# A change to a kernel

A Trainium2 kernel in raw Bass. Each change is traced through the code before it is run; then its result is given, and at the end why.

## The inputs

From the reference program:

~~~python
kernel_name = 'mk_gnn_resnorm_d1_gnn_r8_71a1ea'
~~~

The reference program's inputs, by name, type and shape:

~~~text
x: float32 [12500, 16]
src: int32 [400000]
dst: int32 [400000]
edge_attr_13: float32 [400000, 13]
L0_gnn_fnet_w1: float32 [13, 32]
L0_gnn_fnet_b1: float32 [32]
L0_gnn_fnet_w2: float32 [32, 256]
L0_gnn_fnet_b2: float32 [256]
L0_gnn_gru_w_ih: float32 [48, 16]
L0_gnn_gru_w_hh: float32 [48, 16]
L0_gnn_gru_b_ih: float32 [48]
L0_gnn_gru_b_hh: float32 [48]
~~~

## The kernel

This version passes the check below. Parts that the changes do not touch are left out, as marked.

~~~python
from contextlib import ExitStack
import concourse.bass as bass
from concourse import mybir
P = 128
BANK = 512
F32 = mybir.dt.float32
I32 = mybir.dt.int32
U32 = mybir.dt.uint32
ALU = mybir.AluOpType
ACT = mybir.ActivationFunctionType
AX_X = mybir.AxisListType.X
WIN = 12
SPAN = 160
XWIN = 64
TPB = 16
BPS = 4
TPS = TPB * BPS
HT = 8
HPB = TPB // HT
HPS = TPS // HT
QT = 4
QPB = TPB // QT
QPS = TPS // QT
TQ = TPB // 2
META = 16
QUADS = 4
QS = 32
CNT = 32
LN_EPS = 1e-5
BY_PE = (2, 1, 2, 1, 2, 1, 2, 1)
BY_POOL = tuple(HT - n for n in BY_PE)
TG = sum(BY_PE)
AR = 25
KB = 4
I16 = mybir.dt.int16
def pe_tiles(k):
    first = sum(BY_PE[:k])
    return range(first, first + BY_PE[k])
def gnn_program(nc, x, x_t, src_tiles, src_pe_rows, src_pe_cols, dst_rows, dst_tiles, ef_t, w1_diag, w2_io, w2_oi,
                ih_t, hh_t, gate_b, out):
    N, C = x.shape
    NSUP = dst_rows.shape[0]
    SE = TPS * P
    EFR = ef_t.shape[1]
    HA = w2_oi.shape[0]
    HID = HA - 1
    WC = C * C
    CA = C + 1
    EDGE_TILES = 3125
    NBLK = NSUP * BPS
    NT = NSUP * TPS
    PAIRS = NSUP // 2
    PROWS = XWIN + HA
    GROUP = TQ * WIN
    Q = N // QUADS
    KP = N // (KB * AR)
    RP = 125
    RJ = Q // RP
    ROUNDS = 2
    JW = BANK // P
    STEPS = [(RP * j, RP * min(JW, RJ - j), j, min(JW, RJ - j)) for j in range(0, RJ, JW)]
    GW = RP * JW
    NS = len(STEPS)
    assert KP * KB * AR == N and KP <= P
    assert NSUP % 2 == 1 and NSUP <= P and N % QUADS == 0 and Q % RP == 0 and C == 16
    assert (NSUP - 1) * TPS < EDGE_TILES <= NT and HA == 33
    def real_tiles(s, b, half):
        if not isinstance(s, int) or s < NSUP - 1:
            return HT
        return max(0, min(HT, EDGE_TILES - (s * TPS + b * TPB + half * HT)))
    def ring(rnd, i, par):
        whole = rnd * NSUP + par
        return whole % 2, i + (whole // 2 + 1)
    def pool_tiles(s, b, half):
        if isinstance(s, int) and s == 0:
            return HT
        return min(BY_POOL[b * HPB + half], real_tiles(s, b, half))
    def landed(rnd, i, par, b, half):
        buf, use = ring(rnd, i, par)
        usual = BY_POOL[b * HPB + half]
        more = 0
        for r in range(rnd + 1):
            first_buf, _ = ring(r, 0, 0)
            last_buf, _ = ring(r, PAIRS, 0)
            if first_buf == buf:
                more += pool_tiles(0, b, half) - usual
            if last_buf == buf and (r < rnd or isinstance(i, int) and 2 * i + par == NSUP - 1):
                more += pool_tiles(NSUP - 1, b, half) - usual
        return use * (16 * usual) + 16 * more
    def keys_use(rnd, i, par):
        buf, use = ring(rnd, i, par)
        return use - sum(ring(r, 0, 0)[0] == buf for r in range(rnd + 1))
    def pe_count(rnd, s, n):
        return (rnd * (NSUP - 1) + s - 1) * TG + n
    table2 = nc.dram_tensor("h_rows", [N, C], F32, kind="Internal").ap()
    meta_d = nc.dram_tensor("meta_d", [NSUP, META], I32, kind="Internal").ap()
    base_d = nc.dram_tensor("base_d", [NSUP, TPS], F32, kind="Internal").ap()
    low_d = nc.dram_tensor("low_d", [NSUP, BPS], F32, kind="Internal").ap()
    key_d = nc.dram_tensor("key_d", [NSUP, TG * P], I16, kind="Internal").ap()
    shift_d = nc.dram_tensor("shift_d", [TQ, NSUP, 2 * BPS], F32, kind="Internal").ap()
    with ExitStack() as ctx:
        def sb(name, shape, dt=F32):
            return ctx.enter_context(nc.sbuf_tensor(name, shape, dt))
        def ps(name, shape):
            return ctx.enter_context(nc.psum_tensor(name, shape, F32))
        def sem(name):
            return ctx.enter_context(nc.semaphore(name))
# ... lines 108 to 130 left out
        ef = sb("ef", [EFR, 2, HPS, P])
        h_sb = sb("h_sb", [P, 2, TPS, HA])
        xg = sb("xg", [P, 2, TPS, CA])
        rel = sb("rel", [P, NT])
        fan = sb("fan", [P, 2, HT, CA, WIN])
        pev = sb("pev", [P, CA, BPS * TQ, WIN])
        agg_sb = sb("agg_sb", [P, 2, GROUP])
        agg_t = sb("agg_t", [GROUP, 2 * BPS, CNT + C])
        slot_of = sb("slot_of", [GROUP, NSUP * 2 * BPS])
# ... lines 140 to 152 left out
        table = sb("table", [P, KB, AR * C])
        keys = sb("keys", [P, 2, TG * P], I16)
        at_pe = sb("at_pe", [P, NSUP * TG])
        src_hot = sb("src_hot", [P, 2, KB, P])
        at_hot = sb("at_hot", [P, TG, AR])
        picked = sb("picked", [P, 2, C, AR])
# ... lines 159 to 161 left out
        off_b = acc_all[:, 0:NT]
        out_b = acc_all[:, NT:2 * NT]
        dst_sb = inv_all[:].bitcast(I32)
        spare = pev[:].rearrange("p a b c -> p (a b c)")
        xrows = table[:].rearrange("p k w -> p (k w)")[0:RP, 0:QUADS * RJ * C].rearrange(
            "p (q j c) -> p q j c", q=QUADS, j=RJ)
        src_row, whole_row, key_row = (spare[0:NSUP, m * TG * P:(m + 1) * TG * P] for m in range(3))
        fan_all = fan[:].rearrange("p k a b c -> p (k a b c)")
        src_col, whole_col, key_col = (fan_all[:, m * NSUP * TG:(m + 1) * NSUP * TG] for m in range(3))
        key_out = src_row.bitcast(I16)[:, 0:TG * P]
        r_q, z_q, t_q, n_q = (spare[:, m * 2 * GW:(m + 1) * 2 * GW].rearrange("p (k w) -> p k w", k=2)
# ... lines 173 to 180 left out
        ps_g = [ps_all[:, b * BANK:b * BANK + AR * C] for b in (3, 6)]
# ... lines 182 to 188 left out
        I_N, R, Z, H_N = range(4)
        def ps_window(b):
            return ps_all[:, 5 * BANK + (b % 2) * SPAN:5 * BANK + (b % 2 + 1) * SPAN]
# ... lines 192 to 204 left out
        s_ef = [sem(f"s_ef{k}") for k in range(2)]
# ... lines 206 to 214 left out
        s_g = sem("s_g")
        s_picked = sem("s_picked")
        s_xg_pe = sem("s_xg_pe")
        s_h = sem("s_h")
        s_relu = sem("s_relu")
        s_hot = sem("s_hot")
        s_fan = sem("s_fan")
        s_p = sem("s_p")
        s_pev = sem("s_pev")
        s_agg = sem("s_agg")
# ... lines 225 to 255 left out
        NET_LOADS = 4
        GRU_LOADS = 4 * QUADS
        FILLED_NET, FILLED_GRU, FILLED_PSUM = 1, 2, 3
        def node_rows(table, c):
            off, w, _, jn = STEPS[c]
            return table.rearrange("(q n) c -> q n c", q=QUADS)[:, off:off + w, :].rearrange(
                "q (p j) c -> p q (j c)", j=jn)
        def step_rows(t, c):
            _, _, j, jn = STEPS[c]
            return t[:, :, j:j + jn, :]
        def step_bank(c):
            jn = STEPS[c][3]
            lo = TR_BANK0 + (c % 2) * BANK
            return ps_all[0:RP, lo:lo + jn * P].rearrange(
                "p (j q c) -> p q j c", q=QUADS, c=QS)[:, :, :, C:2 * C]
        block = ctx.enter_context(nc.Block())
        def for_supers(eng, emit):
            emit(0, 0)
            emit(0, 1)
            with eng.Fori(1, PAIRS) as i:
                emit(i, 0)
                emit(i, 1)
            emit(PAIRS, 0)
        def is_first(i, par):
            return isinstance(i, int) and i == 0 and par == 0
        def is_last(i):
            return isinstance(i, int) and i == PAIRS
        def wait_pos(eng, s, value):
            if not (isinstance(value, int) and value <= 0):
                eng.wait_ge(s, value)
        @block.sync
        def _(sp):
            for rnd in range(ROUNDS):
                def emit(i, par, rnd=rnd):
                    sup = 2 * i + par
                    done = rnd * NSUP + sup - 1
                    buf, _ = ring(rnd, i, par)
                    wait_pos(sp, s_super, done)
                    sp.dma_start(idx[:, buf, :], src_tiles[bass.ds(sup * P, P), :]).then_inc(s_idx[buf], 16)
                    wait_pos(sp, s_h, done * HPS)
                    sp.dma_start(ef[:, buf], ef_t[bass.ds(sup, 1)].rearrange("a r k e -> r (a k) e")).then_inc(
                        s_ef[buf], 16)
                    if is_first(i, par) and rnd == 0:
                        sp.dma_start(src_row.bitcast(I32), src_pe_rows).then_inc(s_src, 16)
                        sp.dma_start(src_col.bitcast(I32), src_pe_cols).then_inc(s_src, 16)
                        sp.dma_start(table[0:KP].rearrange("p k w -> p (k w)"),
                                     x.rearrange("(p n) c -> p (n c)", p=KP)).then_inc(s_node, 16)
                        sp.wait_ge(s_key, 1)
                        sp.dma_start(key_d, key_out).then_inc(s_key_d, 16)
                        sp.wait_ge(s_key_d, 16)
                    if not is_last(i):
                        sp.dma_start(keys[:, 1 - buf, :],
                                     key_d[bass.ds(sup + 1, 1), :].to_broadcast([P, TG * P])).then_inc(
                                         s_keys[1 - buf], 16)
                    if is_first(i, par) and rnd > 0:
                        sp.wait_ge(s_g, rnd * (NSUP - 1) * TG)
                        sp.wait_ge(s_table, 16 * NS * rnd)
                        sp.dma_start(table[0:KP].rearrange("p k w -> p (k w)"),
                                     table2.rearrange("(p n) c -> p (n c)", p=KP)).then_inc(s_node, 16)
                for_supers(sp, emit)
            sp.wait_ge(s_g, ROUNDS * (NSUP - 1) * TG)
            for c in range(NS):
                sp.dma_start(step_rows(xrows, c), node_rows(x, c)).then_inc(s_xrows, 16)
            sp.wait_ge(s_y, 1)
            for c in range(NS):
                sp.dma_start(node_rows(out, c), step_rows(rows, c)).then_inc(s_out, 16)
            sp.wait_ge(s_out, 16 * NS)
            sp.wait_ge(s_table, 16 * NS * (ROUNDS - 1))
        @block.gpsimd
        def _(pool):
# ... lines 326 to 335 left out
            for rnd in range(ROUNDS):
# ... lines 337 to 339 left out
                def emit(i, par, rnd=rnd, rows_of=rows_of):
                    sup = 2 * i + par
                    buf, use = ring(rnd, i, par)
                    pool.wait_ge(s_idx[buf], 16 * use)
                    wait_pos(pool, s_super, rnd * NSUP + sup - 1)
                    pool.nop(nofuse=True)
                    for b in range(BPS):
                        for half in range(HPB):
                            for t in range(pool_tiles(sup, b, half)):
                                at = b * TPB + half * HT + t
                                pool.indirect_dma_start(
                                    out=xg[:, buf, at, 0:C], out_offset=None, in_=rows_of,
# ... lines 352 to 355 left out
                if rnd < ROUNDS - 1:
                    for c, (off, w, _, _) in enumerate(STEPS):
                        pool.wait_ge(s_norm, NS * rnd + c + 1)
                        nodes = acc[:, 0:N].rearrange("a (q n) -> a q n", q=QUADS)[:, :, off:off + w]
                        pool.memset(nodes, 0.0).then_inc(s_zero, 1)
                    pool.memset(acc[:, N:N + SPAN], 0.0).then_inc(s_zero, 1)
        @block.scalar
        def _(act):
# ... lines 364 to 367 left out
            for j in range(2):
                act.dma_start(w2s[j * XWIN:j * XWIN + HA, :, j * C:(j + 1) * C], w2_io).then_inc(s_net, 16)
            act.dma_start(w2_sb[:], w2_oi).then_inc(s_net, 16)
            act.dma_start(dst_sb, dst_tiles).then_inc(s_dst, 16)
            act.wait_ge(s_iota, 1)
            for t in range(1, TQ):
                act.dma_start(lane[t * WIN:(t + 1) * WIN, :], lane[0:WIN, :]).then_inc(s_lane, 16)
            act.wait_ge(s_tab, 11)
            act.dma_start(base_d, lo_hi[:, 0, :]).then_inc(s_meta_w, 16)
# ... lines 377 to 380 left out
            act.dma_start(base_b, base_d.rearrange("s t -> (s t)").unsqueeze(0)
                          .to_broadcast([P, NT])).then_inc(s_meta, 16)
            act.dma_start(low_b[:], low_d.rearrange("s t -> (s t)").unsqueeze(0)
                          .to_broadcast([P, NBLK])).then_inc(s_meta, 16)
            act.dma_start(meta[:], meta_d.rearrange("s m -> (s m)").unsqueeze(0)).then_inc(s_meta, 16)
            for t in range(TQ):
                act.dma_start(slot_of[t * WIN:(t + 1) * WIN, :],
                              shift_d[t].rearrange("s g -> (s g)").unsqueeze(0)
                              .to_broadcast([WIN, NSUP * 2 * BPS])).then_inc(s_slot, 16)
            act.wait_ge(s_fill, FILLED_GRU)
            for q in range(QUADS):
# ... lines 392 to 397 left out
            def relu(sup, buf, k):
                act.wait_ge(s_h, sup * HPS + k + 1)
                act.activation(h_sb[:, buf, k * HT:(k + 1) * HT, :].rearrange("p t k -> p (t k)"),
                               ps_h[:, 0:HT * HA], ACT.Relu).then_inc(s_relu, 1)
            def keep_products(rnd, quad, b, k):
                ci = CA if rnd == 0 else C
                act.wait_ge(s_p, quad + 1)
                bank = ps_p[k % 2][0:PROWS, 0:2 * CA * WIN].rearrange(
                    "p (u i n) -> p u i n", u=2, i=CA)[:, :, 0:ci, :]
                at = b * TQ + 2 * k
                act.copy(pev[0:PROWS, 0:ci, at:at + 2, :].rearrange("p i u n -> p u i n"),
                         bank).then_inc(s_pev, 1)
            def keep_agg(rnd, sup):
                kinds = 2 if rnd == 0 else 1
                act.wait_ge(s_agg, sup + 1)
                act.copy(agg_sb[:, 0:kinds, :].rearrange("p k g -> p (k g)"),
                         ps_agg[:, 0:kinds * GROUP]).then_inc(s_agg_sb, 1)
            def keep_turned(rnd, sup):
                kinds = 2 if rnd == 0 else 1
                act.wait_ge(s_turn, sup + 1)
                act.copy(agg_t[:].rearrange("p g (a k c) -> p g a k c", a=3, k=1)[:, :, 0:2 * kinds - 1:2, 0, :],
                         ps_agg[0:GROUP, 2 * GROUP:2 * GROUP + kinds * P].rearrange(
                             "p (k g c) -> p g k c", k=kinds, c=C)).then_inc(s_agg_t, 1)
            def pack(rnd, c):
                off, w, _, _ = STEPS[c]
                if rnd == 0:
                    for q in range(0, QUADS, 2):
                        last = act.copy(inv_q[QS * q:QS * q + C, off:off + w],
                                        acc[CNT:CNT + C, q * Q + off:q * Q + off + w])
                    last.then_inc(s_cnt, 1)
                for q in range(QUADS):
                    last = act.copy(mh[QS * q:QS * q + C, off:off + w],
                                    acc[0:C, q * Q + off:q * Q + off + w])
                last.then_inc(s_pack, 1)
            def to_rows(rnd, c):
                k = rnd * NS + c + 1
                act.wait_ge(s_tr, k)
                act.copy(step_rows(rows, c), step_bank(c)).then_inc(s_rows, 1)
                act.wait_ge(s_rows, k)
                act.dma_start(node_rows(table2, c), step_rows(rows, c)).then_inc(s_table, 16)
# ... lines 438 to 440 left out
            for rnd in range(ROUNDS):
                def emit(i, par, rnd=rnd):
                    sup = rnd * NSUP + 2 * i + par
                    buf, _ = ring(rnd, i, par)
                    for b in range(BPS):
                        if b == 0 and not is_first(i, par):
                            keep_agg(rnd, sup - 1)
                        for half in range(HPB):
                            for k in range(half * QPB // HPB, (half + 1) * QPB // HPB):
                                keep_products(rnd, sup * QPS + b * QPB + k, b, k)
                            if b == 1 and half == 1 and not is_first(i, par):
                                keep_turned(rnd, sup - 1)
                            if not (is_last(i) and rnd == ROUNDS - 1):
                                if b == 0 and half == 0:
                                    wait_pos(act, s_super, sup)
                                relu(sup + 1, 1 - buf, b * HPB + half)
                for_supers(act, emit)
                keep_agg(rnd, rnd * NSUP + NSUP - 1)
                keep_turned(rnd, rnd * NSUP + NSUP - 1)
# ... lines 460 to 486 left out
        def _(pe):
            pe.wait_ge(s_net, 16 * NET_LOADS)
            def hidden(rnd, i, par, sup, k):
                buf, use = ring(rnd, i, par)
                if k == 0:
                    pe.wait_ge(s_ef[buf], 16 * use)
                wait_pos(pe, s_relu, sup * HPS + k)
                pe.matmul(ps_h[:, 0:HT * HA], ef[:, buf, k, :], w1_sb[:],
                          start=True, stop=True).then_inc(s_h, 1)
            def gather_rows(rnd, s, k):
                for n in pe_tiles(k):
                    count = pe_count(rnd, s, n)
                    pe.wait_ge(s_src_hot, count + 1)
                    wait_pos(pe, s_picked, count - 1)
                    for kb in range(KB):
                        last = pe.matmul(ps_g[n % 2], src_hot[0:KP, n % 2, kb, :], table[0:KP, kb, :],
                                         start=(kb == 0), stop=(kb == KB - 1))
                    last.then_inc(s_g, 1)
            def products(rnd, sup, buf, b, half):
                cols = (CA if rnd == 0 else C) * WIN
                pe.wait_ge(s_fan, sup * HPS + b * HPB + half + 1)
                for k in range(half * QPB // HPB, (half + 1) * QPB // HPB):
                    quad = sup * QPS + b * QPB + k
                    wait_pos(pe, s_pev, quad - 1)
                    for u in range(2):
                        for j in range(2):
                            t = 2 * j + u
                            last = pe.matmul(
                                ps_p[k % 2][j * XWIN:j * XWIN + HA, u * CA * WIN:u * CA * WIN + cols],
                                h_sb[:, buf, b * TPB + k * QT + t, :],
                                fan[:, k // 2, (k % 2) * QT + t].rearrange("p i n -> p (i n)")[:, 0:cols],
                                start=True, stop=True)
                    last.then_inc(s_p, 1)
            def aggregate(rnd, sup):
                pe.wait_ge(s_pev, (sup + 1) * QPS)
                pe.wait_ge(s_super, sup + 1)
                for i in range(C):
                    for b in range(BPS):
                        last = pe.matmul(ps_agg[b * 2 * C:(b + 1) * 2 * C, 0:GROUP], w2s[0:PROWS, i, :],
                                         pev[0:PROWS, i, b * TQ:(b + 1) * TQ, :].rearrange("p t n -> p (t n)"),
                                         start=(i == 0), stop=(i == C - 1))
                if rnd == 0:
                    for b in range(BPS):
                        last = pe.matmul(ps_agg[b * 2 * C:(b + 1) * 2 * C, GROUP:2 * GROUP], pick[0:PROWS, :],
                                         pev[0:PROWS, C, b * TQ:(b + 1) * TQ, :].rearrange("p t n -> p (t n)"),
                                         start=True, stop=True)
                last.then_inc(s_agg, 1)
            def turn(rnd, sup):
                pe.wait_ge(s_agg_sb, sup + 1)
                for kind in range(2 if rnd == 0 else 1):
                    lo = 2 * GROUP + kind * P
                    last = pe.matmul(ps_agg[0:GROUP, lo:lo + P], agg_sb[:, kind, :], ident[:],
                                     start=True, stop=True)
                last.then_inc(s_turn, 1)
            def scatter(rnd, sup, pair):
                rows_out = CNT + C if rnd == 0 else C
                if pair == 0:
                    pe.wait_ge(s_agg_t, sup + 1)
                    pe.wait_ge(s_place, sup + 1)
                wait_pos(pe, s_add, sup * BPS + 2 * pair)
                for b in (2 * pair, 2 * pair + 1):
                    for j in range(2):
                        last = pe.matmul(ps_window(b)[0:rows_out, :], agg_t[:, 2 * b + j, 0:rows_out],
                                         place[:, 2 * b + j, :], start=(j == 0), stop=(j == 1))
                last.then_inc(s_sc, 1)
            for k in range(HPS):
                hidden(0, 0, 0, 0, k)
# ... lines 554 to 560 left out
            for rnd in range(ROUNDS):
                if rnd > 0:
                    pe.wait_ge(s_rows, NS * rnd)
                def emit(i, par, rnd=rnd):
                    s = 2 * i + par
                    sup = rnd * NSUP + s
                    buf, _ = ring(rnd, i, par)
                    pe.wait_ge(s_relu, (sup + 1) * HPS)
                    for b in range(BPS):
                        if b == 0 and not is_first(i, par):
                            aggregate(rnd, sup - 1)
                        for half in range(HPB):
# ... lines 573 to 577 left out
                            if b == 2 and half == 1 and not is_first(i, par):
                                scatter(rnd, sup - 1, 0)
                            if not is_last(i):
                                hidden(rnd, i + par, 1 - par, sup + 1, b * HPB + half)
                                if is_first(i, par) and b == 0 and half == 0:
                                    pe.wait_ge(s_node, 16 * (rnd + 1))
                                gather_rows(rnd, s + 1, b * HPB + half)
                            elif rnd < ROUNDS - 1:
                                hidden(rnd + 1, 0, 0, sup + 1, b * HPB + half)
                    more = pe.value_load(meta[0:1, bass.ds(s * META + 2 * BPS, 1)],
                                         min_val=0, max_val=N // XWIN + 1)
                    with pe.If(more > 0):
# ... lines 590 to 609 left out
                scatter(rnd, rnd * NSUP + NSUP - 1, 0)
                scatter(rnd, rnd * NSUP + NSUP - 1, 1)
                pe.wait_ge(s_gru, 16 * GRU_LOADS)
                if rnd < ROUNDS - 1:
                    pe.wait_ge(s_relu, (rnd + 1) * NSUP * HPS + HPS)
                pe.wait_ge(s_agg_t, (rnd + 1) * NSUP)
                def transposes(c):
                    off, w, _, jn = STEPS[c]
                    pe.wait_ge(s_new, rnd * NS + c + 1)
                    if c >= 2:
                        pe.wait_ge(s_rows, rnd * NS + c - 1)
                    for j in range(jn):
                        col = TR_BANK0 + (c % 2) * BANK + j * P
                        nodes = mh[:, off:off + w].rearrange("c (p j) -> c j p", j=jn)[:, j, :]
                        last = pe.matmul(ps_all[0:RP, col:col + P], nodes, ident[:], start=True, stop=True)
                    last.then_inc(s_tr, 1)
                for c, (off, w, _, _) in enumerate(STEPS):
                    k = rnd * NS + c
# ... lines 628 to 630 left out
                    def gate(g, lo, both=mh[:, off:off + w], w=w):
                        return pe.matmul(ps_all[:, lo:lo + w], gate_w[:, g, :], both, start=True, stop=True)
# ... lines 633 to 642 left out
        def _(dve):
            links = [0]
            def link(ins):
                links[0] += 1
                ins.then_inc(s_link, 1)
                dve.wait_ge(s_link, links[0])
# ... lines 649 to 665 left out
            def key_of(key, src, whole):
                link(dve.tensor_scalar(whole.bitcast(I32), src.bitcast(I32), 0.5, 1.0 / AR, ALU.add, ALU.mult))
                link(dve.tensor_scalar(key, whole.bitcast(I32), float(AR), None, ALU.mult))
                link(dve.tensor_tensor(whole, src.bitcast(I32), key, ALU.subtract))
                link(dve.tensor_scalar(whole, whole, 0.0, float(AR), ALU.is_lt, ALU.mult))
                link(dve.tensor_tensor(key, key, whole, ALU.subtract))
            key_of(key_row, src_row, whole_row)
            dve.tensor_copy(key_out, key_row).then_inc(s_key, 1)
            key_of(key_col, src_col, whole_col)
            dve.tensor_tensor(at_pe[:], src_col.bitcast(I32), key_col, ALU.subtract)
            dve.wait_ge(s_dst, 32)
            by_tile = dst_nat[0:NSUP, :].rearrange("s (t e) -> s t e", t=TPS)
            dve.tensor_reduce(lo_hi[:, 0, :], by_tile, AX_X, ALU.min).then_inc(s_tab, 1)
            dve.tensor_reduce(lo_hi[:, 1, :], by_tile, AX_X, ALU.max).then_inc(s_tab, 1)
            dve.wait_ge(s_tab, 2)
            dve.tensor_reduce(low[:], lo_hi[:, 0, :].rearrange("s (b t) -> s b t", b=BPS),
                              AX_X, ALU.min).then_inc(s_tab, 1)
            dve.wait_ge(s_tab, 3)
            low_t = low[:].unsqueeze(2).to_broadcast([NSUP, BPS, TPB])
            def by_block(t):
                return t.rearrange("s (b t) -> s b t", b=BPS)
# ... lines 687 to 706 left out
            dve.wait_ge(s_tab, 9)
            dve.tensor_reduce(meta_w[:, BPS:2 * BPS], by_block(far_i[:]), AX_X, ALU.max).then_inc(s_tab, 1)
            dve.wait_ge(s_tab, 10)
            dve.tensor_reduce(meta_w[:, 2 * BPS:2 * BPS + 1], meta_w[:, BPS:2 * BPS], AX_X, ALU.max)
            dve.drain().then_inc(s_tab, 1)
            dve.wait_ge(s_meta, 48)
            def in_tiles(t):
                return t.rearrange("p (b t) -> p b t", t=TPB)
# ... lines 715 to 724 left out
            dve.memset(inv_all[:], 1.0)
            dve.wait_ge(s_slot, 16 * TQ)
            dve.wait_ge(s_lane, 16 * (TQ - 1))
            link(dve.tensor_scalar(slot_of[:], slot_of[:], lane[:, 0:1], None, ALU.add))
            dve.drain()
# ... lines 730 to 738 left out
            def one_hot(s, b, half):
                col = s * TPS + (b * TPB + half * HT)
                dve.tensor_tensor(hot[:, half], near,
                                  rel[:, bass.ds(col, HT)].unsqueeze(2).to_broadcast([P, HT, WIN]),
                                  ALU.is_equal).then_inc(s_hot, 1)
            def spread(rnd, i, par, sup, b, half):
                buf, _ = ring(rnd, i, par)
                at = b * TPB + half * HT
                ci = CA if rnd == 0 else C
                dve.wait_ge(s_hot, sup * HPS + b * HPB + half + 1)
                wait_pos(dve, s_p, sup * QPS + (b * HPB + half - 1) * (QPB // HPB))
                dve.wait_ge(s_xg[buf][b][half], landed(rnd, i, par, b, half))
                if not is_first(i, par):
                    dve.wait_ge(s_xg_pe, pe_count(rnd, 2 * i + par, sum(BY_PE[:b * HPB + half + 1])))
                dve.tensor_tensor(fan[:, half, :, 0:ci, :],
                                  xg[:, buf, at:at + HT, 0:ci].unsqueeze(3).to_broadcast([P, HT, ci, WIN]),
                                  hot[:, half].unsqueeze(2).to_broadcast([P, HT, ci, WIN]),
                                  ALU.mult).then_inc(s_fan, 1)
            def rows_hot(rnd, s):
                wait_pos(dve, s_picked, pe_count(rnd, s, 0))
                dve.tensor_tensor(at_hot[:], iota_ps[:, 0:AR].unsqueeze(1).to_broadcast([P, TG, AR]),
                                  at_pe[:, bass.ds(s * TG, TG)].unsqueeze(2).to_broadcast([P, TG, AR]),
                                  ALU.is_equal).then_inc(s_at_hot, 1)
            def src_hots(rnd, i, par, s, k):
                buf, use = ring(rnd, i, par)
                if k == 0:
                    dve.wait_ge(s_keys[buf], 16 * keys_use(rnd, i, par))
                for n in pe_tiles(k):
                    dve.tensor_tensor(src_hot[:, n % 2],
                                      keys[:, buf, n * P:(n + 1) * P].unsqueeze(1).to_broadcast([P, KB, P]),
                                      iota_key.unsqueeze(2).to_broadcast([P, KB, P]),
                                      ALU.is_equal).then_inc(s_src_hot, 1)
            def pick_rows(rnd, s, k):
                if k == 0:
                    dve.wait_ge(s_at_hot, rnd * (NSUP - 1) + s)
                for n in pe_tiles(k):
                    dve.wait_ge(s_g, pe_count(rnd, s, n) + 1)
                    wait_pos(dve, s_xg_pe, pe_count(rnd, s, n) - 1)
                    dve.tensor_tensor(picked[:, n % 2], ps_g[n % 2].rearrange("p (a c) -> p c a", a=AR),
                                      at_hot[:, n].unsqueeze(1).to_broadcast([P, C, AR]),
                                      ALU.mult).then_inc(s_picked, 1)
            def keep_rows(rnd, s, buf, k):
                for n in pe_tiles(k):
                    at = k * HT + BY_POOL[k] + n - sum(BY_PE[:k])
                    dve.wait_ge(s_picked, pe_count(rnd, s, n) + 1)
                    dve.tensor_reduce(xg[:, buf, at, 0:C], picked[:, n % 2], AX_X, ALU.add).then_inc(s_xg_pe, 1)
            def places(s, sup):
                wait_pos(dve, s_sc, 2 * sup)
                dve.tensor_tensor(place[:], iota_ps[0:GROUP].unsqueeze(1).to_broadcast([GROUP, 2 * BPS, SPAN]),
                                  slot_of[:, bass.ds(s * 2 * BPS, 2 * BPS)].unsqueeze(2).to_broadcast(
                                      [GROUP, 2 * BPS, SPAN]),
                                  ALU.is_equal).then_inc(s_place, 1)
            def add_windows(rnd, s, sup, pair):
                rows_out = CNT + C if rnd == 0 else C
                for b in (2 * pair, 2 * pair + 1):
                    start = dve.value_load(meta[0:1, bass.ds(s * META + b, 1)], min_val=0, max_val=N)
                    if b % 2 == 0:
                        dve.wait_ge(s_sc, 2 * sup + pair + 1)
                    wait_pos(dve, s_add, sup * BPS + b)
                    window = acc[0:rows_out, bass.ds(start, SPAN)]
                    dve.tensor_tensor(window, window, ps_window(b)[0:rows_out, :], ALU.add).then_inc(s_add, 1)
            for rnd in range(ROUNDS):
                if rnd > 0:
                    dve.wait_ge(s_zero, (NS + 1) * rnd)
                one_hot(0, 0, 0)
                def emit(i, par, rnd=rnd):
# ... lines 805 to 807 left out
                    for b in range(BPS):
                        for half in range(HPB):
# ... lines 810 to 816 left out
                                one_hot(s + 1, 0, 0)
                            if k > 0:
                                if not is_last(i):
                                    pick_rows(rnd, s + 1, k - 1)
                            elif not is_first(i, par):
                                pick_rows(rnd, s, HPS - 1)
                            if not is_last(i):
                                if k == 0:
                                    rows_hot(rnd, s + 1)
                                src_hots(rnd, i + par, 1 - par, s + 1, k)
                            if k > 0:
                                if not is_last(i):
                                    keep_rows(rnd, s + 1, 1 - buf, k - 1)
                            elif not is_first(i, par):
                                keep_rows(rnd, s, buf, HPS - 1)
                            if not is_first(i, par):
                                if b == 1 and half == 0:
                                    places(s - 1, sup - 1)
                                if b == 3:
                                    add_windows(rnd, s - 1, sup - 1, half)
                    more = dve.value_load(meta[0:1, bass.ds(s * META + 2 * BPS, 1)],
                                          min_val=0, max_val=N // XWIN + 1)
                    with dve.If(more > 0):
                        dve.wait_ge(s_relu, (sup + 1) * HPS)
                        dve.memset(rel_x[:], 0.0)
                        dve.drain()
                        with dve.Fori(0, BPS) as b:
# ... lines 844 to 900 left out
                def before_n(c):
                    w = STEPS[c][1]
                    r, t = r_q[:, c % 2, 0:w], t_q[:, c % 2, 0:w]
                    dve.wait_ge(s_rz, rnd * NS + c + 1)
                    dve.wait_ge(s_gate, 2 * (rnd * NS + c + 1))
                    link(dve.scalar_tensor_tensor(out=t, in0=ps_all[:, HN_BANK:HN_BANK + w],
                                                  scalar=bias[:, 5:6], in1=r, op0=ALU.add, op1=ALU.mult))
                    dve.tensor_tensor(t, t, ps_all[:, IN_BANK:IN_BANK + w], ALU.add).then_inc(s_pre, 1)
                def new_h(c):
                    off, w, _, _ = STEPS[c]
                    z, t, n, h = z_q[:, c % 2, 0:w], t_q[:, c % 2, 0:w], n_q[:, c % 2, 0:w], mh[:, off:off + w]
                    dve.wait_ge(s_n, rnd * NS + c + 1)
                    link(dve.tensor_tensor(t, h, n, ALU.subtract))
                    link(dve.tensor_tensor(t, t, z, ALU.mult))
                    dve.tensor_tensor(h, n, t, ALU.add).then_inc(s_new, 1)
                def residual(c):
                    _, _, j, jn = STEPS[c]
                    y, d = step_rows(rows, c), step_rows(cent, c)
                    total, squares = (stat[:, m, :, j:j + jn] for m in range(2))
                    dve.wait_ge(s_tr, rnd * NS + c + 1)
                    dve.tensor_tensor(y, step_bank(c), step_rows(xrows, c), ALU.add).then_inc(s_rows, 1)
                    dve.wait_ge(s_rows, rnd * NS + c + 1)
                    link(dve.tensor_reduce(total, y, AX_X, ALU.add))
# ... lines 924 to 950 left out
def kernel(x, src, dst, edge_attr_13, L0_gnn_fnet_w1, L0_gnn_fnet_b1, L0_gnn_fnet_w2, L0_gnn_fnet_b2,
# ... lines 952 to 955 left out
    def lay(a):
        return np.ascontiguousarray(a)
    N, C = x.shape
    E, FD = edge_attr_13.shape
    HID = L0_gnn_fnet_w1.shape[1]
    HA = HID + 1
    SE = TPS * P
    NSUP = -(-E // SE)
    def padded(a, fill):
        a = np.asarray(a)
        return np.concatenate([a, np.full((NSUP * SE - E,) + a.shape[1:], fill, a.dtype)])
# ... lines 967 to 970 left out
    for t in range(HT):
        w1_diag[t * FD:(t + 1) * FD, t, 0:HID] = np.asarray(L0_gnn_fnet_w1)
        w1_diag[HT * FD, t, 0:HID] = np.asarray(L0_gnn_fnet_b1)
        w1_diag[HT * FD, t, HID] = 1.0
    src_pe = src_p.reshape(NSUP, HPS, HT, P)
    src_pe = np.concatenate([src_pe[:, k, BY_POOL[k]:] for k in range(HPS)], axis=1)
    w2_rows = np.concatenate([np.asarray(L0_gnn_fnet_w2), np.asarray(L0_gnn_fnet_b2)[None, :]]).reshape(HA, C, C)
    arrays = {
        "x": lay(x),
# ... lines 980 to 995 left out
    aps = {k: nc.dram_tensor("in_" + k, a.shape, mybir.dt.from_np(a.dtype), kind="ExternalInput").ap()
           for k, a in arrays.items()}
    out = nc.dram_tensor("out_0", (N, C), F32, kind="ExternalOutput").ap()
# ... lines 999 to 1002 left out
~~~

## The check

Each version is built for the chip and then run in the instruction-level simulator with its race detector on. The run must end, and the outputs must be finite and agree with the reference within bounds. A version can fail by a data race, a semaphore race, a deadlock, NaN or inf, wrong values, a read of memory that it has not written, or a refusal by the build. The simulator fills memory that was never written with NaN and refuses most reads of bytes that still belong to an earlier tile.

## Change 1, to the kernel above

~~~diff
--- before.py
+++ after.py
@@ -9,8 +9,8 @@
 ALU = mybir.AluOpType
 ACT = mybir.ActivationFunctionType
 AX_X = mybir.AxisListType.X
-WIN = 12
-SPAN = 160
+WIN = 10
+SPAN = 144
 XWIN = 64
 TPB = 16
 BPS = 4
@@ -27,15 +27,15 @@
 QS = 32
 CNT = 32
 LN_EPS = 1e-5
-BY_PE = (2, 1, 2, 1, 2, 1, 2, 1)
-BY_POOL = tuple(HT - n for n in BY_PE)
-TG = sum(BY_PE)
+BY_PE = ((2, 2, 2, 1, 2, 2, 2, 1), (2, 2, 2, 2, 2, 2, 2, 1))
+GT = 2
+TG = GT * HPS
 AR = 25
 KB = 4
 I16 = mybir.dt.int16
-def pe_tiles(k):
-    first = sum(BY_PE[:k])
-    return range(first, first + BY_PE[k])
+def pe_tiles(rnd, k):
+    first, some = sum(BY_PE[rnd][:k]), BY_PE[rnd][k]
+    return [(first + j, GT * (k + 1) - some + j) for j in range(some)]
 def gnn_program(nc, x, x_t, src_tiles, src_pe_rows, src_pe_cols, dst_rows, dst_tiles, ef_t, w1_diag, w2_io, w2_oi,
                 ih_t, hh_t, gate_b, out):
     N, C = x.shape
@@ -71,32 +71,33 @@
     def ring(rnd, i, par):
         whole = rnd * NSUP + par
         return whole % 2, i + (whole // 2 + 1)
-    def pool_tiles(s, b, half):
+    def pool_tiles(rnd, s, b, half):
         if isinstance(s, int) and s == 0:
             return HT
-        return min(BY_POOL[b * HPB + half], real_tiles(s, b, half))
+        return min(HT - BY_PE[rnd][b * HPB + half], real_tiles(s, b, half))
     def landed(rnd, i, par, b, half):
-        buf, use = ring(rnd, i, par)
-        usual = BY_POOL[b * HPB + half]
-        more = 0
-        for r in range(rnd + 1):
-            first_buf, _ = ring(r, 0, 0)
-            last_buf, _ = ring(r, PAIRS, 0)
-            if first_buf == buf:
-                more += pool_tiles(0, b, half) - usual
-            if last_buf == buf and (r < rnd or isinstance(i, int) and 2 * i + par == NSUP - 1):
-                more += pool_tiles(NSUP - 1, b, half) - usual
-        return use * (16 * usual) + 16 * more
+        buf, _ = ring(rnd, i, par)
+        earlier = sum(pool_tiles(r, s, b, half) for r in range(rnd) for s in range(NSUP)
+                      if ring(r, s // 2, s % 2)[0] == buf)
+        usual = HT - BY_PE[rnd][b * HPB + half]
+        first = pool_tiles(rnd, 0, b, half) - usual if par == 0 else 0
+        last = pool_tiles(rnd, NSUP - 1, b, half) - usual if isinstance(i, int) and i == PAIRS else 0
+        return i * (16 * usual) + 16 * (earlier + usual + first + last)
     def keys_use(rnd, i, par):
         buf, use = ring(rnd, i, par)
         return use - sum(ring(r, 0, 0)[0] == buf for r in range(rnd + 1))
+    def pe_total(rnd):
+        return (NSUP - 1) * sum(sum(BY_PE[r]) for r in range(rnd))
     def pe_count(rnd, s, n):
-        return (rnd * (NSUP - 1) + s - 1) * TG + n
+        return pe_total(rnd) + (s - 1) * sum(BY_PE[rnd]) + n
+    def pe_slot(rnd, par, n):
+        return ((par + 1) * sum(BY_PE[rnd]) + n) % 2
     table2 = nc.dram_tensor("h_rows", [N, C], F32, kind="Internal").ap()
     meta_d = nc.dram_tensor("meta_d", [NSUP, META], I32, kind="Internal").ap()
     base_d = nc.dram_tensor("base_d", [NSUP, TPS], F32, kind="Internal").ap()
     low_d = nc.dram_tensor("low_d", [NSUP, BPS], F32, kind="Internal").ap()
     key_d = nc.dram_tensor("key_d", [NSUP, TG * P], I16, kind="Internal").ap()
+    h_d = nc.dram_tensor("h_d", [NSUP, P, TPS * HA], F32, kind="Internal").ap()
     shift_d = nc.dram_tensor("shift_d", [TQ, NSUP, 2 * BPS], F32, kind="Internal").ap()
     with ExitStack() as ctx:
         def sb(name, shape, dt=F32):
@@ -133,7 +134,8 @@
         xg = sb("xg", [P, 2, TPS, CA])
         rel = sb("rel", [P, NT])
         fan = sb("fan", [P, 2, HT, CA, WIN])
-        pev = sb("pev", [P, CA, BPS * TQ, WIN])
+        shared = sb("shared", [P, max(CA * BPS * TQ * WIN, 8 * GW + QUADS * RJ * C)])
+        pev = shared[:, 0:CA * BPS * TQ * WIN].rearrange("p (i t n) -> p i t n", i=CA, n=WIN)
         agg_sb = sb("agg_sb", [P, 2, GROUP])
         agg_t = sb("agg_t", [GROUP, 2 * BPS, CNT + C])
         slot_of = sb("slot_of", [GROUP, NSUP * 2 * BPS])
@@ -162,10 +164,11 @@
         off_b = acc_all[:, 0:NT]
         out_b = acc_all[:, NT:2 * NT]
         dst_sb = inv_all[:].bitcast(I32)
-        spare = pev[:].rearrange("p a b c -> p (a b c)")
+        spare = shared[:]
         xrows = table[:].rearrange("p k w -> p (k w)")[0:RP, 0:QUADS * RJ * C].rearrange(
             "p (q j c) -> p q j c", q=QUADS, j=RJ)
-        src_row, whole_row, key_row = (spare[0:NSUP, m * TG * P:(m + 1) * TG * P] for m in range(3))
+        src_row, whole_row = (spare[0:NSUP, m * TG * P:(m + 1) * TG * P] for m in range(2))
+        key_row = h_sb[0:NSUP, 1].rearrange("p t k -> p (t k)")[:, 0:TG * P]
         fan_all = fan[:].rearrange("p k a b c -> p (k a b c)")
         src_col, whole_col, key_col = (fan_all[:, m * NSUP * TG:(m + 1) * NSUP * TG] for m in range(3))
         key_out = src_row.bitcast(I16)[:, 0:TG * P]
@@ -217,6 +220,8 @@
         s_xg_pe = sem("s_xg_pe")
         s_h = sem("s_h")
         s_relu = sem("s_relu")
+        s_h_out = [sem(f"s_h_out{k}") for k in range(2)]
+        s_h_in = [sem(f"s_h_in{k}") for k in range(2)]
         s_hot = sem("s_hot")
         s_fan = sem("s_fan")
         s_p = sem("s_p")
@@ -292,9 +297,10 @@
                     buf, _ = ring(rnd, i, par)
                     wait_pos(sp, s_super, done)
                     sp.dma_start(idx[:, buf, :], src_tiles[bass.ds(sup * P, P), :]).then_inc(s_idx[buf], 16)
-                    wait_pos(sp, s_h, done * HPS)
-                    sp.dma_start(ef[:, buf], ef_t[bass.ds(sup, 1)].rearrange("a r k e -> r (a k) e")).then_inc(
-                        s_ef[buf], 16)
+                    if rnd == 0:
+                        wait_pos(sp, s_h, done * HPS)
+                        sp.dma_start(ef[:, buf], ef_t[bass.ds(sup, 1)].rearrange("a r k e -> r (a k) e")).then_inc(
+                            s_ef[buf], 16)
                     if is_first(i, par) and rnd == 0:
                         sp.dma_start(src_row.bitcast(I32), src_pe_rows).then_inc(s_src, 16)
                         sp.dma_start(src_col.bitcast(I32), src_pe_cols).then_inc(s_src, 16)
@@ -307,13 +313,28 @@
                         sp.dma_start(keys[:, 1 - buf, :],
                                      key_d[bass.ds(sup + 1, 1), :].to_broadcast([P, TG * P])).then_inc(
                                          s_keys[1 - buf], 16)
+                    if rnd == 0 and not is_first(i, par):
+                        sp.wait_ge(s_relu, sup * HPS)
+                        sp.dma_start(h_d[bass.ds(sup - 1, 1)].rearrange("a p w -> p (a w)"),
+                                     h_sb[:, 1 - buf].rearrange("p t k -> p (t k)")).then_inc(s_h_out[1 - buf], 16)
+                    if rnd > 0:
+                        if is_first(i, par):
+                            sp.wait_ge(s_h_out[0], 16 * (PAIRS + 1))
+                            sp.wait_ge(s_h_out[1], 16 * PAIRS)
+                        sp.wait_ge(s_p, done * QPS)
+                        sp.dma_start(h_sb[:, buf].rearrange("p t k -> p (t k)"),
+                                     h_d[bass.ds(sup, 1)].rearrange("a p w -> p (a w)")).then_inc(s_h_in[buf], 16)
                     if is_first(i, par) and rnd > 0:
-                        sp.wait_ge(s_g, rnd * (NSUP - 1) * TG)
+                        sp.wait_ge(s_g, pe_total(rnd))
                         sp.wait_ge(s_table, 16 * NS * rnd)
                         sp.dma_start(table[0:KP].rearrange("p k w -> p (k w)"),
                                      table2.rearrange("(p n) c -> p (n c)", p=KP)).then_inc(s_node, 16)
                 for_supers(sp, emit)
-            sp.wait_ge(s_g, ROUNDS * (NSUP - 1) * TG)
+                if rnd == 0:
+                    sp.wait_ge(s_relu, NSUP * HPS)
+                    last_buf, _ = ring(0, PAIRS, 0)
+                    sp.dma_start(h_d[NSUP - 1], h_sb[:, last_buf].rearrange("p t k -> p (t k)")).then_inc(s_h_out[last_buf], 16)
+            sp.wait_ge(s_g, pe_total(ROUNDS))
             for c in range(NS):
                 sp.dma_start(step_rows(xrows, c), node_rows(x, c)).then_inc(s_xrows, 16)
             sp.wait_ge(s_y, 1)
@@ -345,7 +366,7 @@
                     pool.nop(nofuse=True)
                     for b in range(BPS):
                         for half in range(HPB):
-                            for t in range(pool_tiles(sup, b, half)):
+                            for t in range(pool_tiles(rnd, sup, b, half)):
                                 at = b * TPB + half * HT + t
                                 pool.indirect_dma_start(
                                     out=xg[:, buf, at, 0:C], out_offset=None, in_=rows_of,
@@ -450,9 +471,10 @@
                                 keep_products(rnd, sup * QPS + b * QPB + k, b, k)
                             if b == 1 and half == 1 and not is_first(i, par):
                                 keep_turned(rnd, sup - 1)
-                            if not (is_last(i) and rnd == ROUNDS - 1):
+                            if rnd == 0 and not is_last(i):
                                 if b == 0 and half == 0:
                                     wait_pos(act, s_super, sup)
+                                    wait_pos(act, s_h_out[1 - buf], 16 * (i + par))
                                 relu(sup + 1, 1 - buf, b * HPB + half)
                 for_supers(act, emit)
                 keep_agg(rnd, rnd * NSUP + NSUP - 1)
@@ -493,13 +515,13 @@
                 wait_pos(pe, s_relu, sup * HPS + k)
                 pe.matmul(ps_h[:, 0:HT * HA], ef[:, buf, k, :], w1_sb[:],
                           start=True, stop=True).then_inc(s_h, 1)
-            def gather_rows(rnd, s, k):
-                for n in pe_tiles(k):
-                    count = pe_count(rnd, s, n)
+            def gather_rows(rnd, par, s, k):
+                for n, _ in pe_tiles(rnd, k):
+                    count, slot = pe_count(rnd, s, n), pe_slot(rnd, par, n)
                     pe.wait_ge(s_src_hot, count + 1)
                     wait_pos(pe, s_picked, count - 1)
                     for kb in range(KB):
-                        last = pe.matmul(ps_g[n % 2], src_hot[0:KP, n % 2, kb, :], table[0:KP, kb, :],
+                        last = pe.matmul(ps_g[slot], src_hot[0:KP, slot, kb, :], table[0:KP, kb, :],
                                          start=(kb == 0), stop=(kb == KB - 1))
                     last.then_inc(s_g, 1)
             def products(rnd, sup, buf, b, half):
@@ -565,7 +587,10 @@
                     s = 2 * i + par
                     sup = rnd * NSUP + s
                     buf, _ = ring(rnd, i, par)
-                    pe.wait_ge(s_relu, (sup + 1) * HPS)
+                    if rnd == 0:
+                        pe.wait_ge(s_relu, (sup + 1) * HPS)
+                    else:
+                        pe.wait_ge(s_h_in[buf], 16 * (i + 1))
                     for b in range(BPS):
                         if b == 0 and not is_first(i, par):
                             aggregate(rnd, sup - 1)
@@ -578,12 +603,11 @@
                             if b == 2 and half == 1 and not is_first(i, par):
                                 scatter(rnd, sup - 1, 0)
                             if not is_last(i):
-                                hidden(rnd, i + par, 1 - par, sup + 1, b * HPB + half)
+                                if rnd == 0:
+                                    hidden(rnd, i + par, 1 - par, sup + 1, b * HPB + half)
                                 if is_first(i, par) and b == 0 and half == 0:
                                     pe.wait_ge(s_node, 16 * (rnd + 1))
-                                gather_rows(rnd, s + 1, b * HPB + half)
-                            elif rnd < ROUNDS - 1:
-                                hidden(rnd + 1, 0, 0, sup + 1, b * HPB + half)
+                                gather_rows(rnd, 1 - par, s + 1, b * HPB + half)
                     more = pe.value_load(meta[0:1, bass.ds(s * META + 2 * BPS, 1)],
                                          min_val=0, max_val=N // XWIN + 1)
                     with pe.If(more > 0):
@@ -610,8 +634,7 @@
                 scatter(rnd, rnd * NSUP + NSUP - 1, 0)
                 scatter(rnd, rnd * NSUP + NSUP - 1, 1)
                 pe.wait_ge(s_gru, 16 * GRU_LOADS)
-                if rnd < ROUNDS - 1:
-                    pe.wait_ge(s_relu, (rnd + 1) * NSUP * HPS + HPS)
+                pe.wait_ge(s_relu, NSUP * HPS)
                 pe.wait_ge(s_agg_t, (rnd + 1) * NSUP)
                 def transposes(c):
                     off, w, _, jn = STEPS[c]
@@ -749,7 +772,7 @@
                 wait_pos(dve, s_p, sup * QPS + (b * HPB + half - 1) * (QPB // HPB))
                 dve.wait_ge(s_xg[buf][b][half], landed(rnd, i, par, b, half))
                 if not is_first(i, par):
-                    dve.wait_ge(s_xg_pe, pe_count(rnd, 2 * i + par, sum(BY_PE[:b * HPB + half + 1])))
+                    dve.wait_ge(s_xg_pe, pe_count(rnd, 2 * i + par, sum(BY_PE[rnd][:b * HPB + half + 1])))
                 dve.tensor_tensor(fan[:, half, :, 0:ci, :],
                                   xg[:, buf, at:at + HT, 0:ci].unsqueeze(3).to_broadcast([P, HT, ci, WIN]),
                                   hot[:, half].unsqueeze(2).to_broadcast([P, HT, ci, WIN]),
@@ -763,25 +786,26 @@
                 buf, use = ring(rnd, i, par)
                 if k == 0:
                     dve.wait_ge(s_keys[buf], 16 * keys_use(rnd, i, par))
-                for n in pe_tiles(k):
-                    dve.tensor_tensor(src_hot[:, n % 2],
-                                      keys[:, buf, n * P:(n + 1) * P].unsqueeze(1).to_broadcast([P, KB, P]),
+                for n, u in pe_tiles(rnd, k):
+                    dve.tensor_tensor(src_hot[:, pe_slot(rnd, par, n)],
+                                      keys[:, buf, u * P:(u + 1) * P].unsqueeze(1).to_broadcast([P, KB, P]),
                                       iota_key.unsqueeze(2).to_broadcast([P, KB, P]),
                                       ALU.is_equal).then_inc(s_src_hot, 1)
-            def pick_rows(rnd, s, k):
+            def pick_rows(rnd, par, s, k):
                 if k == 0:
                     dve.wait_ge(s_at_hot, rnd * (NSUP - 1) + s)
-                for n in pe_tiles(k):
+                for n, u in pe_tiles(rnd, k):
+                    slot = pe_slot(rnd, par, n)
                     dve.wait_ge(s_g, pe_count(rnd, s, n) + 1)
                     wait_pos(dve, s_xg_pe, pe_count(rnd, s, n) - 1)
-                    dve.tensor_tensor(picked[:, n % 2], ps_g[n % 2].rearrange("p (a c) -> p c a", a=AR),
-                                      at_hot[:, n].unsqueeze(1).to_broadcast([P, C, AR]),
+                    dve.tensor_tensor(picked[:, slot], ps_g[slot].rearrange("p (a c) -> p c a", a=AR),
+                                      at_hot[:, u].unsqueeze(1).to_broadcast([P, C, AR]),
                                       ALU.mult).then_inc(s_picked, 1)
-            def keep_rows(rnd, s, buf, k):
-                for n in pe_tiles(k):
-                    at = k * HT + BY_POOL[k] + n - sum(BY_PE[:k])
+            def keep_rows(rnd, par, s, buf, k):
+                for n, u in pe_tiles(rnd, k):
+                    at = k * HT + HT - GT + u % GT
                     dve.wait_ge(s_picked, pe_count(rnd, s, n) + 1)
-                    dve.tensor_reduce(xg[:, buf, at, 0:C], picked[:, n % 2], AX_X, ALU.add).then_inc(s_xg_pe, 1)
+                    dve.tensor_reduce(xg[:, buf, at, 0:C], picked[:, pe_slot(rnd, par, n)], AX_X, ALU.add).then_inc(s_xg_pe, 1)
             def places(s, sup):
                 wait_pos(dve, s_sc, 2 * sup)
                 dve.tensor_tensor(place[:], iota_ps[0:GROUP].unsqueeze(1).to_broadcast([GROUP, 2 * BPS, SPAN]),
@@ -817,18 +841,18 @@
                                 one_hot(s + 1, 0, 0)
                             if k > 0:
                                 if not is_last(i):
-                                    pick_rows(rnd, s + 1, k - 1)
+                                    pick_rows(rnd, 1 - par, s + 1, k - 1)
                             elif not is_first(i, par):
-                                pick_rows(rnd, s, HPS - 1)
+                                pick_rows(rnd, par, s, HPS - 1)
                             if not is_last(i):
                                 if k == 0:
                                     rows_hot(rnd, s + 1)
                                 src_hots(rnd, i + par, 1 - par, s + 1, k)
                             if k > 0:
                                 if not is_last(i):
-                                    keep_rows(rnd, s + 1, 1 - buf, k - 1)
+                                    keep_rows(rnd, 1 - par, s + 1, 1 - buf, k - 1)
                             elif not is_first(i, par):
-                                keep_rows(rnd, s, buf, HPS - 1)
+                                keep_rows(rnd, par, s, buf, HPS - 1)
                             if not is_first(i, par):
                                 if b == 1 and half == 0:
                                     places(s - 1, sup - 1)
@@ -837,7 +861,10 @@
                     more = dve.value_load(meta[0:1, bass.ds(s * META + 2 * BPS, 1)],
                                           min_val=0, max_val=N // XWIN + 1)
                     with dve.If(more > 0):
-                        dve.wait_ge(s_relu, (sup + 1) * HPS)
+                        if rnd == 0:
+                            dve.wait_ge(s_relu, (sup + 1) * HPS)
+                        else:
+                            dve.wait_ge(s_h_in[buf], 16 * (i + 1))
                         dve.memset(rel_x[:], 0.0)
                         dve.drain()
                         with dve.Fori(0, BPS) as b:
@@ -973,7 +1000,7 @@
         w1_diag[HT * FD, t, 0:HID] = np.asarray(L0_gnn_fnet_b1)
         w1_diag[HT * FD, t, HID] = 1.0
     src_pe = src_p.reshape(NSUP, HPS, HT, P)
-    src_pe = np.concatenate([src_pe[:, k, BY_POOL[k]:] for k in range(HPS)], axis=1)
+    src_pe = src_pe[:, :, HT - GT:].reshape(NSUP, TG, P)
     w2_rows = np.concatenate([np.asarray(L0_gnn_fnet_w2), np.asarray(L0_gnn_fnet_b2)[None, :]]).reshape(HA, C, C)
     arrays = {
         "x": lay(x),
~~~

### Trace

1. Hunks in order.
 - Constants: `WIN` 12→10, `SPAN` 160→144, so `GROUP`=8·10=80. `BY_PE` becomes one row per round (sums 14 and 15), `GT`=2, `TG`=16. `pe_tiles` gives (n, u).
 - `pool_tiles`, `landed`, `pe_total`, `pe_count`, `pe_slot`: new counts. New DRAM `h_d`.
 - `shared` replaces `pev` storage. `key_row` moves into `h_sb[:,1]`.
 - New semaphores `s_h_out`, `s_h_in`.
 - sync: `ef` loaded in round 0 only; `h_sb` stored to `h_d` in round 0 and loaded back in round 1.
 - scalar: relu in round 0 only, with a wait on `s_h_out`.
 - tensor: `hidden` in round 0 only, `s_h_in` wait, slot argument.
 - vector: slots, u indices, the far-path wait.
 - host: `src_pe` always takes the last two tiles of each half.

2. Sizes. The assertions and NSUP=49 fit N=12500: Q=3125, RJ=25, GW=500, NS=7, KP=125. `shared` is max(17·32·10=5440, 4000+1600=5600)=5600 floats, previously 6528. `src_row` and `whole_row` take 2·2048=4096. `key_row` needs 2048 of the 64·33=2112 in `h_sb[:,1]`. `fan_all` needs 3·49·16=2352 of 2·8·17·10=2720. `keys` grows 2048 B, `at_pe` 784 B, `at_hot` 400 B; `pev`, now in `shared`, alone gives back 3712 B and `fan` 2176 B. Space shrinks. `ps_agg` spans 160+256=416 columns of a 512-column bank, and two windows take 288. The matmul to `ps_agg[0:GROUP, lo:lo+P]` has 80 stationary columns, which is legal.

3. Does `key_row` in `h_sb[:,1]` collide with relu? Super 0 uses buffer 0. The first write to buffer 1 is `relu(sup + 1, 1 - buf, ...)` in ACT's emit(0,0), after `keep_products`, which waits `s_p`≥1. That needs `s_fan` from a spread that the vector queue issues after `tensor_copy(key_out, key_row)`. VectorE is strict FIFO (the Trainium skill, TensorE page, engine queue depths). The key bytes are written by the second `tensor_scalar` before being read. Closed.

4. Store to `h_d`, round 0 (buf = s%2). At emit(s), sync waits `s_relu`≥8s, which is all of super s-1, then stores `h_sb[:,1-buf]`. Relu of s+1 overwrites that buffer after `wait_pos(act, s_h_out[1 - buf], 16 * (i + par))`.
 - s=0: value 0, skipped.
 - s=1 (i=0, par=1): 16 on buffer 0, the store of super 0.
 - s=20 (i=10, par=0): 160 on buffer 1, the stores of 1,3,..19, ten of them.
 - s=47 (i=23, par=1): 384 on buffer 0, the stores of 0..46, 24 of them.

 Super 48 is stored after the loop behind `s_relu`≥392, the exact total of relus. Since ACT waits for each store before the relu that the next same-buffer store depends on, two stores never share a semaphore in flight.

5. Can step 4 deadlock? Sync's emit(s) asks for `s_super`≥s-1, `s_h`≥8(s-1) and `s_relu`≥8s. Relu of s-1 runs in ACT's emit(s-2). None depends on relu s+1, and the `ef` and `keys` loads precede the store. No cycle.

6. Reload in round 1 (buf = 1 for even s, 0 for odd). Sync first waits `s_h_out[0]`≥400 (25 even supers) and `s_h_out[1]`≥384 (24 odd ones), so every DRAM write precedes a read. At s=0, `done`=48: `s_super`≥48 and `s_p`≥768 cover super 47, the last reader of buffer 1. At s=1, `done`=49 covers super 48 on buffer 0. At global super 49+s generally, s-2's products are covered. `s_h_in[buf]` rises once per pair and `pe.wait_ge(s_h_in[buf], 16 * (i + 1))` matches: 16 at i=0, 400 at i=24 on buffer 1. The next load on that buffer follows `s_super`, so increments do not mix. The 2112 floats of all 128 partitions were written by eight relus of 264.

7. What went with removed waits? ACT no longer waits `s_super` in round 1 or at super 48. `pev` reuse is still held by `keep_agg`'s `s_agg`, which follows aggregate's reads. `agg_t` reuse is held by `s_turn`, behind earlier scatters on TensorE, whose matmuls complete in program order (PSUM page). `ps_h` before the gates is held by `pe.wait_ge(s_relu, NSUP * HPS)`. The `ef` ring has no round-1 reader.

8. Pool counts. Pool writes tiles 0..HT-BY_PE-1. For k with 2, u%2 gives tiles 6,7; for 1, u=2k+1 gives tile 7. The host order u=2k+j agrees. `landed` in round 0, k=0, par 0: i=0 gives 16·8; i=10 gives 16·(11·6+2); i=24 adds the last super's difference, 0. For k=7, i=24: usual 7, the last super has 0 real tiles, so 16·(25·7+1-7), equal to 8+23·7. In round 1, `earlier` sums round-0 supers with the same buffer: odd ones for par 0, even ones for par 1. Exact. Unloaded padding tiles keep earlier finite rows.

9. Slots with an odd sum. In round 1 count = 672+15(s-1)+n, so its parity is s-1+n. `pe_slot` gives (par+1)·15+n, the same parity. Round 0 has 14, so n%2. Slots alternate over the whole sequence, across supers and rounds.

10. Reuse with two tiles in neighbouring halves. `src_hots(k)` writes both slots without a wait of its own, but `pick_rows(k-1)` just before waits `s_g` for all of k-1. Gather count c waits `s_picked`≥c-1, so bank 3 or 6 is free; the other bank may be read meanwhile. `pick_rows` waits `s_xg_pe`≥c-1; for the second tile that asks only for earlier halves' reduces, already queued. k=0 is handled by `pick_rows(rnd, par, s, HPS - 1)`. No hang, no bank conflict.

11. Round change of shares: k=3 has tile 6 by Pool in round 0 and by TensorE in round 1. Round 1, s=1 overwrites buffer 0 after super 48's spread waited for its landings. `spread`'s `s_xg_pe` target uses `BY_PE[rnd]` prefixes and matches. Table reload waits `s_g`≥672=48·14; the end waits 1392=48·29.

12. Narrower `WIN`/`SPAN`: edges outside are left to the `more > 0` path, whose body and metadata lines are left out. Its new DVE wait names the right `h_sb` buffer.

13. Weighing: the riskiest access is the round-1 DMA into `h_sb`. `sp.wait_ge(s_p, done * QPS)` with `s_super` and the two `s_h_out` waits closes it. No printed line yields a fault. The remaining doubt lies in left-out uses of the resized names and the far path. The forecast is a pass.

Verdict before the run: it passes the check (chance of passing: 82 in 100).

### Result

The version passed the check. It also gave the right result on a Trainium2 chip.

## Why change 1 passed

A near version failed with a semaphore race:

~~~text
SemaphoreRace: Activation (I-1979) waits for semaphore $146 s_h_out >= 16, which can be met by SP (I-65) (incremented it to 16) and also by SP (I-105) (incremented it to 32): on hardware the wait may pass after either.
~~~

From that version to this one:

~~~diff
--- before.py
+++ after.py
@@ -221,5 +221,5 @@
         s_h = sem("s_h")
         s_relu = sem("s_relu")
-        s_h_out = sem("s_h_out")
+        s_h_out = [sem(f"s_h_out{k}") for k in range(2)]
         s_h_in = [sem(f"s_h_in{k}") for k in range(2)]
         s_hot = sem("s_hot")
@@ -317,8 +317,9 @@
                         sp.wait_ge(s_relu, sup * HPS)
                         sp.dma_start(h_d[bass.ds(sup - 1, 1)].rearrange("a p w -> p (a w)"),
-                                     h_sb[:, 1 - buf].rearrange("p t k -> p (t k)")).then_inc(s_h_out, 16)
+                                     h_sb[:, 1 - buf].rearrange("p t k -> p (t k)")).then_inc(s_h_out[1 - buf], 16)
                     if rnd > 0:
                         if is_first(i, par):
-                            sp.wait_ge(s_h_out, 16 * NSUP)
+                            sp.wait_ge(s_h_out[0], 16 * (PAIRS + 1))
+                            sp.wait_ge(s_h_out[1], 16 * PAIRS)
                         sp.wait_ge(s_p, done * QPS)
                         sp.dma_start(h_sb[:, buf].rearrange("p t k -> p (t k)"),
@@ -333,5 +334,5 @@
                     sp.wait_ge(s_relu, NSUP * HPS)
                     last_buf, _ = ring(0, PAIRS, 0)
-                    sp.dma_start(h_d[NSUP - 1], h_sb[:, last_buf].rearrange("p t k -> p (t k)")).then_inc(s_h_out, 16)
+                    sp.dma_start(h_d[NSUP - 1], h_sb[:, last_buf].rearrange("p t k -> p (t k)")).then_inc(s_h_out[last_buf], 16)
             sp.wait_ge(s_g, pe_total(ROUNDS))
             for c in range(NS):
@@ -474,5 +475,5 @@
                                 if b == 0 and half == 0:
                                     wait_pos(act, s_super, sup)
-                                    wait_pos(act, s_h_out, 16 * sup)
+                                    wait_pos(act, s_h_out[1 - buf], 16 * (i + par))
                                 relu(sup + 1, 1 - buf, b * HPB + half)
                 for_supers(act, emit)
~~~

The near version broke at the round-0 `h_sb` stores, because stores from both buffers can be in flight at once. At sup=1 ACT must know that super 0's store has left buffer 0 before `relu(sup + 1, 1 - buf, ...)` overwrites it.

Super 1's store, in sync's emit for super 2, needs `s_super` ≥ 1, `s_h` ≥ 8 and `s_relu` ≥ 16. ACT itself waits for the same `s_super` count just before its wait on `s_h_out`, and the relus already issued imply the `s_h` count. ACT issues those relus in the emit before its sup=1 wait, so nothing holds that store behind the wait.

In the near version both stores raised one `s_h_out`, and `wait_pos(act, s_h_out, 16 * sup)` asked for 16. The message names ACT's wait for 16, met by an SP increment to 16 or another to 32; SP raises `s_h_out` only with these stores, in order, so they are the stores of supers 0 and 1.

The deciding rule is in the DMA page of the Trainium skill: the 16 increments of one DMA come from engines that finish independently, so two DMAs in flight on one semaphore can fill a count before the first has landed. The message applies the same rule.

Here `.then_inc(s_h_out[1 - buf], 16)` separates the buffers. The next increment of `s_h_out[0]` is super 2's store, which needs super 2's relus, issued after ACT's wait for 16. Sync's totals are exact: 25 even stores give 400, 24 odd ones 384.

The trace in hindsight. Step 4 decided it: "two stores never share a semaphore in flight" is the property the near version lacked, and its values 16, 160 and 384 recount correctly. Step 13 calls the round-1 load riskiest; the near run broke at the round-0 wait that step 4 closes.

Step 2 takes N=12500 from the shape of `x`. Steps 6 and 7 lean on left-out lines, for who raises `s_super` and where `turn` stands among the scatters. Step 12 leaves the far path's body and metadata unseen. The simulator pass settles these doubts for the checker's run; the right result on the chip is one further run.

To carry over. When alternating buffers are drained by DMAs that can be in flight together, check that every later DMA that raises the waited semaphore is ordered after the wait, or after the increments that the wait counts. One semaphore per buffer does this when each buffer's next store depends on work issued after that wait.
